# A change to a kernel

A Trainium2 kernel in Tile for eight cores. Each change is traced through the code before it is run; then its result is given, and at the end why.

## The inputs

From the reference program:

~~~python
kernel_name = 'mk_macaron_d1_jaxref_r4_fe6fb5'
~~~

The reference program's inputs, by name, type and shape, before any split over the cores:

~~~text
L0_attn_u: bfloat16 [2, 1024, 512]
L0_attn_W_in: bfloat16 [2320, 512]
L0_attn_conv_w: bfloat16 [1280, 1, 4]
L0_attn_conv_b: bfloat16 [1280]
L0_attn_dt_bias: bfloat16 [16]
L0_attn_A_log: bfloat16 [16]
L0_attn_D: bfloat16 [16]
L0_attn_norm_w: bfloat16 [1024]
L0_attn_W_out: bfloat16 [512, 1024]
L0_ffn_W_router: bfloat16 [512, 8]
L0_ffn_We_gate: bfloat16 [8, 512, 352]
L0_ffn_We_up: bfloat16 [8, 512, 352]
L0_ffn_We_down: bfloat16 [8, 352, 512]
L0_ffn_Ws_gate: bfloat16 [512, 704]
L0_ffn_Ws_up: bfloat16 [512, 704]
L0_ffn_Ws_down: bfloat16 [704, 512]
~~~

## The kernel

This version passes the check below. Parts that the changes do not touch are left out, as marked.

~~~python
import contextlib
import numpy as np
import ml_dtypes
import concourse.bass as bass
import concourse.tile as tile
from concourse import mybir
# ... lines 7 to 12 stand in the diff
NE, DE, DS, D = 8, 352, 704, 512
HALO = 4
CAP = 96
EC = 3
T1 = 256 + HALO
GROUPS = [list(range(8))]
def input_shard_spec():
    return {}
def kernel(tc, ins, outs):
    nc = tc.nc
    out = outs[0]
    u = ins["L0_attn_u"][:, :, :].rearrange("b s d -> (b s) d")
# ... lines 25 to 38 stand in the diff
        q = r % 4
        msk[r * P:(r + 1) * P, 0] = 0.0 if q == 0 else 1.0
        for k in range(3):
            msk[r * P:(r + 1) * P, 1 + k] = 1.0 if k < q else 0.0
        msk[r * P:(r + 1) * P, 4] = i < 64
        msk[r * P:(r + 1) * P, 5] = i >= 64
    msk_d = nc.inline_tensor(msk, name="msk")
    pid = nc.partition_id()
    with tc.sbuf_pool(name="w", bufs=1) as W, \
            tc.sbuf_pool(name="a", bufs=1) as A, \
            tc.psum_pool(name="ps", bufs=4) as PS:
        def wk(shape, dt=F32):
            return PS.tile(shape, dt, tag="wk", name="wk")
        def acc(shape, dt=F32):
            return PS.tile(shape, dt, tag="acc", name="acc")
        def warm(n):
            pw_ = wk([P, P])
            for _ in range(n):
                tc.keep_in_program_order(nc.tensor.matmul(pw_[:], lhsT=ident, rhs=ident, start=True, stop=True))
        stage = contextlib.ExitStack()
        L2 = stage.enter_context(tc.sbuf_pool(name="l2", bufs=1))
        f1s = contextlib.ExitStack()
        F1 = f1s.enter_context(tc.sbuf_pool(name="f1", bufs=1))
        H1 = f1s.enter_context(tc.sbuf_pool(name="h1", bufs=3))
        x_h = F1.tile([HALO, D], BF, name="x_h")
        x_m = F1.tile([P, 2, D], BF, name="x_m")
# ... lines 65 to 76 stand in the diff
        su = W.tile([P, 4, DS], BF, name="su")
        sd = W.tile([P, 6, D], BF, name="sd")
        eg = W.tile([P, 4, NE * DE + 32], BF, name="eg")
        eu = W.tile([P, 4, NE * DE + 32], BF, name="eu")
        ed = W.tile([P, NE * EC, D], BF, name="ed")
        nc.vector.memset(eg[:, :, NE * DE:], 0.0)
        nc.vector.memset(eu[:, :, NE * DE:], 0.0)
        wsg = ins["L0_ffn_Ws_gate"][:, :].rearrange("(k p) h -> p k h", p=P)
        wsu = ins["L0_ffn_Ws_up"][:, :].rearrange("(k p) h -> p k h", p=P)
        for a0, a1 in ((0, 256), (256, DS)):
            nc.sync.dma_start(out=sg[:, :, a0:a1], in_=wsg[:, :, a0:a1])
            nc.sync.dma_start(out=su[:, :, a0:a1], in_=wsu[:, :, a0:a1])
# ... lines 89 to 93 left out
        winT = W.tile([P, 4, 2320], BF, name="winT")
        woT = W.tile([P, 8, D], BF, name="woT")
        mk = W.tile([P, 6], F32, name="mk")
        cw = W.tile([P, 10, 4], BF, name="cw")
        cbias = W.tile([P, 10], BF, name="cbias")
        nw = W.tile([P, 8], BF, name="nw")
        hp = W.tile([1, 48], BF, name="hp")
        for e in range(NE):
            nc.sync.dma_start(out=eg[:, :, e * DE:(e + 1) * DE], in_=weg[e].rearrange("(k p) h -> p k h", p=P))
            nc.sync.dma_start(out=eu[:, :, e * DE:(e + 1) * DE], in_=weu[e].rearrange("(k p) h -> p k h", p=P))
            nc.sync.dma_start(out=ed[:, e * EC:e * EC + 2, :], in_=wed[e, 0:256, :].rearrange("(m p) d -> p m d", p=P))
            nc.sync.dma_start(out=ed[0:96, e * EC + 2, :], in_=wed[e, 256:352, :])
            if e == 1:
                nc.sync.dma_start(out=mk[:], in_=msk_d[bass.ds(pid * P, P), :])
# ... lines 108 to 110 left out
                for j, nm in enumerate(("L0_attn_dt_bias", "L0_attn_A_log", "L0_attn_D")):
                    nc.sync.dma_start(out=hp[:, j * 16:(j + 1) * 16], in_=ins[nm][:].rearrange("(o k) -> o k", o=1))
        for r0, r1 in ((1024, 2320), (0, 1024)):
            nc.sync.dma_start_transpose(out=winT[:, :, r0:r1], in_=W_in[r0:r1, :])
        nc.sync.dma_start_transpose(out=woT[:], in_=W_out[:, :])
        nhalf = W.tile([P, 4], F32, name="nhalf")
        nc.vector.memset(nhalf[:], -0.5)
        phase = {"load": None, "acts": []}
        def nosync(later, earlier):
            tc.add_manual_dep(later.ins, earlier.ins.name,
                              mybir.DependencyInfo(mybir.DependencyClass.NoSync, mybir.DependencyReason.DATA), reason="table set")
        def tset(name):
            ld = nc.scalar.preload_act_table_set(name)
            for a_ in phase["acts"]:
                nosync(ld, a_)
            phase["load"], phase["acts"] = ld, []
        def act(*args, **kw):
            a_ = nc.scalar.activation(*args, **kw)
            nosync(a_, phase["load"])
            phase["acts"].append(a_)
            return a_
        SILU, EXPS = "silu_and_others", "natural_log_exp_and_others"
# ... lines 133 to 145 stand in the diff
            two = F.tile([P, n, 8], F32, name="two_" + tag)
            nc.vector.memset(two[:], -3.0e38)
            for j in range(n):
                nc.vector.max(top[:, j, :], lg[:, j, :])
            ex = F.tile([P, n, NE], F32, name="ex_" + tag)
            nc.vector.tensor_tensor(ex[:], lg[:], top[:, :, 0:1].to_broadcast([P, n, NE]), OP.subtract)
            th = F.tile([P, n, NE], F32, name="th_" + tag)
            act(th[:], ex[:], AF.Tanh, scale=0.5)
            yield
            nc.vector.tensor_copy(two[:, :, 0:2], top[:, :, 0:2])
            for j in range(n):
# ... lines 157 to 163 stand in the diff
            nc.vector.scalar_tensor_tensor(ex[:], th[:], 1.0, ex[:], OP.add, OP.mult)
            sm = F.tile([P, n], F32, name="sm_" + tag)
            nc.vector.tensor_reduce(sm[:], ex[:], AX.X, OP.add)
            yield
            nc.vector.reciprocal(sm[:], sm[:])
            nc.vector.tensor_tensor(sel[:], sel[:], ex[:], OP.mult)
            if len(cmb) == 1:
                nc.vector.tensor_tensor(cmb[0][:], sel[:], sm[:, :].unsqueeze(2).to_broadcast([P, n, NE]), OP.mult)
            else:
                nc.vector.tensor_tensor(sel[:], sel[:], sm[:, :].unsqueeze(2).to_broadcast([P, n, NE]), OP.mult)
# ... lines 174 to 179 stand in the diff
            chunks.append((sg, su, m * P, w_, sd[:w_, m, :], []))
        for m in range(NE * EC):
            e, j = divmod(m, EC)
            w_ = min(P, DE - j * P)
            chunks.append((eg, eu, e * DE + j * P, w_, ed[:w_, m, :], [(0, w_, e)]))
        NCH = len(chunks)
        def ffn(H, xT, T, cbr, seq, down, hdt, late_ok=False):
            pend = []
            for item in seq:
                if callable(item):
                    item()
                    continue
                ci, (a0, a1) = item
                g_, u_, c0, w_, dw, segs = chunks[ci]
                n = a1 - a0
                pg, pu = wk([P, n]), wk([P, n])
                for k in range(4):
                    nc.tensor.matmul(pg[:w_, :], lhsT=g_[:, k, c0:c0 + w_], rhs=xT[:, k, a0:a1], start=k == 0, stop=k == 3)
                for k in range(4):
                    nc.tensor.matmul(pu[:w_, :], lhsT=u_[:, k, c0:c0 + w_], rhs=xT[:, k, a0:a1], start=k == 0, stop=k == 3)
                if late_ok and a0 == P:
                    h_ = H.tile([P, P], BF, tag=f"hl{ci}", bufs=1, name="s_")
                else:
                    h_ = H.tile([P, T], hdt if segs else BF, tag="s" if segs else "h2", name="s_")
                act(h_[:w_, :n], pg[:w_, :], AF.Silu)
                nc.vector.tensor_tensor(h_[:w_, :n], h_[:w_, :n], pu[:w_, :], OP.mult)
                if segs:
                    h2 = H.tile([P, T], BF, tag="h2", name="h2")
                    for p0, p1, e in reversed(segs):
                        nc.vector.tensor_tensor(h2[0:p1, :n], h_[0:p1, :n], cbr[0:p1, e, a0:a1], OP.mult)
                    h_ = h2
                pend.append((ci, h_, w_, dw, a0, a1))
                if len(pend) > 1:
# ... lines 213 to 231 stand in the diff
        nc.vector.memset(mv[:], 1.0)
        for j, (ap, r) in enumerate(rows1):
            st = F1.tile([P, 6], F32, name=f"st{j}")
            nc.vector.bn_stats(st[:r], ap)
            nc.vector.bn_aggr(mv[:r, j, :], st[:r])
        rs = F1.tile([P, 3], F32, name="rs")
        nc.vector.tensor_scalar_add(rs[:], mv[:, :, 1], 1e-5)
        rsqrt_pow(rs[:], rs[:], 3)
        xrT = F1.tile([P, 4, T1], BF, name="xrT")
        xT = F1.tile([P, 4, T1], BF, name="xT")
        def tp(dst, rows, tiles, T, eng):
            for hf in range(2):
                pt = wk([P, 2, T], BF)
                for kk in range(2):
                    k = hf * 2 + kk
                    for ap, (c0, n) in zip(rows, tiles):
                        nc.tensor.transpose(pt[:, kk, c0:c0 + n], ap[:n, k * P:(k + 1) * P], ident[:n, :n])
                if eng[hf] == "v":
                    nc.vector.tensor_copy(dst[:, 2 * hf:2 * hf + 2, :], pt[:])
                else:
                    nc.scalar.copy(dst[:, 2 * hf:2 * hf + 2, :], pt[:])
        nA = HALO + P
        poA = [acc([P, 2, nA]) for _ in range(2)]
        poB = acc([P, 4, P])
        zrow = F1.tile([1, 512], BF, name="zrow")
        nc.vector.memset(zrow[:], 0.0)
        for p_ in (poA[0][:], poA[1][:], poB[:]):
            n_ = p_.shape[1] * p_.shape[2]
            nc.tensor.matmul(p_.rearrange("p a b -> p (a b)"), lhsT=ones[0:1, :], rhs=zrow[:, :n_], start=True, stop=False)
        warm(12)
        tp(xrT, [ap for ap, _ in rows1], t1, T1, "aa")
        warm(8)
        xns = []
        for j, (ap, r) in enumerate(rows1):
            xn = F1.tile([P, D], BF, name=f"xn{j}")
            nc.vector.tensor_scalar(xn[:r], ap, mv[:r, j, 0:1], rs[:r, j:j + 1], OP.subtract, OP.mult)
            xns.append(xn)
        tp(xT, xns, t1, T1, "va")
        pl = wk([P, 4, NE])
        for j, (c0, r) in enumerate(t1):
            for k in range(4):
                nc.tensor.matmul(pl[:r, j, :], lhsT=xrT[:, k, c0:c0 + r], rhs=wr[:, k, :], start=k == 0, stop=k == 3)
# ... lines 274 to 280 stand in the diff
            cs = F1.tile([P, NE], F32, name="cs")
            nc.vector.tensor_copy(cs[:], pl[:, 3, :])
            nm = F1.tile([P, 3], F32, name="nm")
            nc.vector.tensor_scalar_mul(nm[:], mv[:, :, 0], -1.0)
            for j, (c0, r) in enumerate(t1):
# ... lines 286 to 292 stand in the diff
        cbf = W.tile([P, 10], F32, name="cbf")
        nwf = W.tile([P, 8], F32, name="nwf")
        identf = W.tile([P, P], F32, name="identf")
        dg = W.tile([P, 10, 4, P], BF, name="dg")
        dD = W.tile([P, 8, P], BF, name="dD")
        def to_cols(dst, src):
            v = src.rearrange("p k (j two) -> p k j two", two=2)
            nc.vector.tensor_scalar_mul(dst, v[:, :, :, 0], mk[:, 4:5])
            nc.vector.scalar_tensor_tensor(dst, v[:, :, :, 1], mk[:, 5:6], dst, OP.mult, OP.add)
        def setup():
            php = wk([P, 48])
            nc.tensor.matmul(php[:], lhsT=ones[0:1, :], rhs=hp[:], start=True, stop=True)
            nc.vector.tensor_copy(hpb[:], php[:])
            to_cols(Dcol[:], hpb[:, 32:48].unsqueeze(1))
            nc.gpsimd.tensor_copy(cwf[:], cw[:])
            nc.gpsimd.tensor_copy(cbf[:], cbias[:])
            nc.gpsimd.tensor_copy(nwf[:], nw[:])
            nc.gpsimd.tensor_copy(identf[:], ident)
            for k in (8, 0, 1, 2, 3, 4, 5, 6, 7, 9):
                for t in range(4):
                    nc.gpsimd.tensor_scalar_mul(dg[:, k, t, :], ident, cwf[:, k, t:t + 1])
            for j in range(8):
                nc.gpsimd.tensor_scalar_mul(dD[:, j, :], ident, Dcol[:, 0, j:j + 1])
# ... lines 316 to 333 stand in the diff
                    nc.tensor.matmul(poA[k // 2][:, k % 2, 0:HALO], lhsT=x_h[:, kx], rhs=ident2[:HALO, :HALO], start=False, stop=False)
                    nc.tensor.matmul(poB[:, k, :], lhsT=x_m[:, 1, kx], rhs=ident2, start=False, stop=False)
# ... lines 336 to 344 stand in the diff
        x1T, x1lo = x1HL[:, 0], x1HL[:, 1]
        def ln2_part(b):
            c0, n = (0, nA) if b == 0 else (nA, P)
            src = [poA[0][:], poA[1][:]] if b == 0 else [poB[:, 0:2, :], poB[:, 2:4, :]]
            cl = slice(c0, c0 + n)
            nc.vector.tensor_scalar_mul(x1T[:, 0:2, cl], src[0], 0.5)
            nc.scalar.mul(x1T[:, 2:4, cl], src[1], 0.5)
            pm = wk([P, n])
            for k in range(4):
                nc.tensor.matmul(pm[:], lhsT=onesd, rhs=x1T[:, k, cl], start=k == 0, stop=k == 3)
            yield
            for hf in range(2):
                ks = slice(2 * hf, 2 * hf + 2)
                nc.vector.tensor_tensor(xcs[:, 0, ks, cl], x1T[:, ks, cl], pm[:].unsqueeze(1).to_broadcast([P, 2, n]), OP.subtract)
                nc.scalar.square(xcs[:, 1, ks, cl], xcs[:, 0, ks, cl])
            yield
            pv = wk([P, 2])
            grp = [(0, HALO + b * P, P)] + ([(1, 0, HALO)] if b == 0 else [])
# ... lines 363 to 365 left out
            rv = L2.tile([P, 2], F32, name=f"rv{b}")
            if b == 0:
                nc.vector.memset(rv[:], 1.0)
            for j, t0, r in grp:
                nc.vector.tensor_scalar_add(rv[:r, j:j + 1], pv[:r, j:j + 1], 1e-5)
            ng = len(grp)
            pw = rsqrt_pow(rv[:, :ng], rv[:, :ng], ng)
            if b == 0:
                nc.vector.tensor_scalar_mul(rv[:, 1:2], rv[:, 1:2], mk[:, 0:1])
            yield
            pr = wk([P, n])
            for j, t0, r in grp:
                nc.tensor.matmul(pr[:, t0 - c0:t0 - c0 + r], lhsT=rv[:r, j:j + 1].to_broadcast([r, P]), rhs=identf[:r, :r],
                                 start=True, stop=True)
            xo = nc.vector.tensor_tensor(xn2T[:, :, cl], xcs[:, 0, :, cl], pr[:].unsqueeze(1).to_broadcast([P, 4, n]), OP.mult)
            yield pw, xo
            for hf in range(2):
                ks = slice(2 * hf, 2 * hf + 2)
# ... lines 384 to 394 stand in the diff
        tset(EXPS)
        Aneg = MB.tile([P, 16], F32, name="Aneg")
        act(Aneg[:], hpb[:, 16:32], AF.Exp)
        dts = MB.tile([P, 2, 16], F32, name="dts")
        a_bf = MB.tile([P, 2, 16], BF, name="a_bf")
        al = [MB.tile([P, 16, P], BF, name=f"al{c}", tag=f"al{c}") for c in range(2)]
        def dt_part(c):
            pdt = wk([P, 16])
            for k in range(4):
                nc.tensor.matmul(pdt[:], lhsT=xn2T[:, k, HALO + c * P:HALO + (c + 1) * P], rhs=winT[:, k, 2304:2320],
                                 start=k == 0, stop=k == 3)
            dtr = MB.tile([P, 16], F32, name=f"dtr{c}")
            nc.vector.tensor_tensor(dtr[:], pdt[:], hpb[:, 0:16], OP.add)
# ... lines 408 to 411 left out
            nc.vector.scalar_tensor_tensor(dts[:, c, :], dtr[:], 0.0, ab[:], OP.max, OP.add)
            nc.vector.scalar_tensor_tensor(a_bf[:, c, :], dts[:, c, :], -1.0, Aneg[:], OP.mult, OP.mult)
        def al_part(c):
            for hs, eng in ((slice(0, 8), nc.gpsimd), (slice(8, 16), nc.vector)):
                eng.tensor_tensor(al[c][:, hs], sgt.unsqueeze(1).to_broadcast([P, 8, P]),
                                  a_bf[:, c, hs].unsqueeze(2).to_broadcast([P, 8, P]), OP.mult)
        xbc = MB.tile([P, 10, T1], BF, name="xbc", tag="xbc")
        def in_part(b):
            cl = slice(0, nA) if b == 0 else slice(nA, T1)
            n = cl.stop - cl.start
            for gi, (k0, k1) in enumerate(((8, 10), (0, 3), (3, 6), (6, 8))):
                px = wk([P, k1 - k0, n])
# ... lines 424 to 429 left out
                else:
                    nc.scalar.copy(xbc[:, k0:k1, cl], px[:])
# ... lines 432 to 473 left out
        inc0 = cc.remote_dma_broadcast_einops(evt[:], tot[:], remote_sem=cc.sems[0], repeat="R p f -> S p R f")
# ... lines 475 to 478 left out
        for _ in range(3):
# ... lines 480 to 499 left out
        def conv(k, dst):
            pb = wk([P, 256])
# ... lines 502 to 536 left out
        for g in range(2):
            gs = slice(512 * g, 512 * (g + 1))
            for j in range(4 * g, 4 * g + 4):
                conv(j, xsT[:, j, :])
            pt = acc([P, 2, 4, P], BF)
# ... lines 542 to 546 left out
        pt = wk([P, 2, P], BF)
# ... lines 548 to 550 left out
        for g in range(2):
# ... lines 552 to 560 left out
            incs.append(cc.remote_dma_broadcast_einops(every[g][:].rearrange("p r j n -> p r (j n)"),
                                                       pay[g][:].rearrange("p j n -> p (j n)"),
                                                       remote_sem=cc.sems[1 + g], repeat="R p f -> S p R f"))
        def xd(c):
            for g in range(2):
                gs = slice(512 * g, 512 * (g + 1))
# ... lines 567 to 577 left out
        G = MB.tile([P, 2, P], BF, name="G")
# ... lines 579 to 603 left out
        yo = MB.tile([P, 8, P], BF, name="yo", tag="X0")
# ... lines 605 to 611 left out
        for c in range(2):
            cs_ = slice(c * P, (c + 1) * P)
            for g in range(2):
                gs = slice(4 * g, 4 * g + 4)
                py = acc([P, 4, P])
# ... lines 617 to 630 left out
        for c in range(2):
            pt = wk([P, 4, P])
# ... lines 633 to 649 left out
        x2 = L2.tile([P, 2, D], F32, name="x2", tag="x1z")
        def mix(c):
            cs_ = slice(c * P, (c + 1) * P)
            for g in range(2):
                gs = slice(4 * g, 4 * g + 4)
# ... lines 655 to 661 left out
        def proj(c):
# ... lines 663 to 668 left out
            nc.vector.tensor_scalar(rr[:, c:c + 1], pss[:], 1.0 / 1024, 1e-5, OP.mult, OP.add)
            rsqrt_pow(rr[:, c:c + 1], rr[:, c:c + 1], 1)
            nc.vector.scalar_tensor_tensor(x2[:, c, :], px[:], rr[:, c:c + 1], x1[:, c, :], OP.mult, OP.add)
# ... lines 672 to 679 left out
        F2 = stage.enter_context(tc.sbuf_pool(name="f2", bufs=1, reuse_waits="tile"))
        H2 = stage.enter_context(tc.sbuf_pool(name="h2", bufs=3, reuse_waits="tile"))
        t2 = [(0, P), (P, P)]
        xl3 = F2.tile([P, 4, 256], BF, name="xl3")
        x3 = L2.tile([P, 2, 1024], BF, name="x3", tag="x1HL")
        xT3 = x3[:, 0].rearrange("p (k t) -> p k t", k=4)
        xn3 = [x3[:, 1, c * D:(c + 1) * D] for c in range(2)]
        xf3 = [F2.tile([P, D], F32, name=f"xf3{c}") for c in range(2)]
        xlo = [F2.tile([P, D], BF, name=f"xlo{c}") for c in range(2)]
        def ln3_a(c):
            nc.vector.bn_stats(st3[:, c, :], x2[:, c, :])
# ... lines 691 to 693 left out
        def t3(dst, row, c, eng):
            pt = wk([P, 4, P], BF)
            for k in range(4):
                nc.tensor.transpose(pt[:, k, :], row[:, k * P:(k + 1) * P], ident)
            if eng == "v":
                nc.vector.tensor_copy(dst[:, :, c * P:(c + 1) * P], pt[:])
            else:
                nc.scalar.copy(dst[:, :, c * P:(c + 1) * P], pt[:])
        def ln3_b(c):
            nc.vector.tensor_scalar(xn3[c], x2[:, c, :], mv3[:, c, 0:1], rs3[:, c:c + 1], OP.subtract, OP.mult)
            t3(xT3, xn3[c], c, "a")
        def ln3_c(c):
# ... lines 706 to 717 stand in the diff
            yield
            ln3_c(1)
            t3(xl3, xlo[1], 1, "a")
            yield
            pl = wk([P, 2, NE])
            for j, (c0, r) in enumerate(t2):
                for hl, xx in enumerate((xT3, xl3)):
                    for k in range(4):
                        nc.tensor.matmul(pl[:, j, :], lhsT=xx[:, k, c0:c0 + P], rhs=wr[:, k, :],
# ... lines 727 to 802 stand in the diff
        def down_half(v, ci, hc, w_, dw):
            nc.tensor.matmul(pf1[v][:], lhsT=hc, rhs=dw[:, v * 256:(v + 1) * 256], start=ci == 0, stop=ci == 5)
        def down2(ci, h_, w_, dw, a0, a1):
            if a0 == 0:
                nc.tensor.matmul(pf0[:], lhsT=h_[:w_, 0:P], rhs=dw, start=ci == 0, stop=False)
            if a1 == 256:
                args = (ci, h_[:w_, P - a0:256 - a0], w_, dw)
                down_half(0, *args)
                if ci >= LATE:
                    late.append(args)
# ... lines 813 to 818 left out
        fin0 = F2.tile([P, D], BF, name="fin0")
        fin1 = [F2.tile([P, 256], BF, name=f"fin1{v}") for v in range(2)]
        all0 = F2.tile([P, 8, D], BF, name="all0")
        all1 = [F2.tile([P, 8, 256], BF, name=f"all1{v}") for v in range(2)]
        ov = out[:, :, :].rearrange("b s d -> (b s) d").rearrange("(r c p) d -> c p r d", c=2, p=P)
        LATE = 3
        seq2 = [(0, (0, P)), lambda: ln3_b(1), (1, (0, P)), step(r2), (0, (P, 256)), (2, (0, P)), step(r2),
                (1, (P, 256)), step(r2), (3, (0, P)), step(r2), (2, (P, 256)), step(r2), (4, (0, P)), step(r2), (5, (0, P)), step(r2)]
        with tc.collective(replica_groups=GROUPS, shared_outs=[all0[:], all1[0][:], all1[1][:]], sems=3) as cc:
# ... lines 828 to 848 stand in the diff
                    down_half(1, *args)
                nc.vector.scalar_tensor_tensor(fin1[v][:], pf1[v][:], 0.5, x2[:, 1, v * 256:(v + 1) * 256], OP.mult, OP.add)
            parts = [(fin0, all0, ov[0])] + [(fin1[v], all1[v], ov[1][:, :, v * 256:(v + 1) * 256]) for v in range(2)]
            for arm in tc.SwitchCoreId([mybir.EngineType.Pool, mybir.EngineType.SP], n=256):
                rank = arm.logical % 8
                if rank == 0:
                    cc.wait_entry_barrier(synchronizes=[all0[:]])
                    for fin, _, o_ in parts:
                        nc.sync.dma_start(out=o_[:, 0, :], in_=fin[:])
                    for n_, (_, al_, o_) in enumerate(parts):
                        cc.wait_inc(cc.sems[n_], 4 * 8 + 3 * 16, acquire=[al_[:]])
                        nc.sync.dma_start(out=o_[:, 1:8, :], in_=al_[:, 1:8, :])
                else:
                    peer = get_cc_xor_peer_info(arm.logical, rank, node_id_4=arm.node_id_4)
                    for n_, (fin, al_, _) in enumerate(parts):
                        cc.remote_dma(al_[:, rank, :], fin[:], remote_sem=cc.sems[n_], pid=peer.peer_pid,
                                      routing_id=peer.peer_routing_id, dma_engine_mask=peer.peer_dma_mask)
        stage.close()
~~~

## The check

Each version is built for the chip and then run in the instruction-level simulator with its race detector on. The run must end, and the outputs must be finite and agree with the reference within bounds. A version can fail by a data race, a semaphore race, a deadlock, NaN or inf, wrong values, a read of memory that it has not written, or a refusal by the build. The simulator fills memory that was never written with NaN and refuses most reads of bytes that still belong to an earlier tile. Tile gives a tile its slot at its first write; tiles of one tag take their slots in the order in which the code first writes them, while other ready work may be reordered; a deadlock over slots is found when the kernel is built.

## Change 1, to the kernel above

~~~diff
--- before.py
+++ after.py
@@ -7,6 +7,7 @@
 from concourse.replica_groups import get_cc_xor_peer_info
 F32 = mybir.dt.float32
 BF = mybir.dt.bfloat16
+I32 = mybir.dt.int32
 AF = mybir.ActivationFunctionType
 OP = mybir.AluOpType
 AX = mybir.AxisListType
@@ -25,14 +26,16 @@
     W_in, W_out = ins["L0_attn_W_in"], ins["L0_attn_W_out"]
     P = 128
     i = np.arange(P)
-    cst = np.zeros((P, 8 * P), np.float32)
+    cst = np.zeros((P, 8 * P + NE * HALO), np.float32)
     cst[:, 0:128] = np.eye(P)
     cst[:, 256:384] = (i[:, None] <= i[None, :])
     cst[:, 384:512] = 1.0
     cst[:, 512:640] = (i[:, None] > i[None, :])
     cst[:, 640:768] = 1.0 / D
     cst[:, 768:896] = 2.0 * np.eye(P)
-    cst[:, 896:1024] = i[None, :] + 1.0
+    cst[:, 896:992] = i[None, :CAP] + 1.0
+    cst[:, 992:996] = 1000.0
+    cst[CAP:CAP + HALO, 1024:] = np.tile(np.eye(HALO), (1, NE))
     cst_d = nc.inline_tensor(cst.astype(ml_dtypes.bfloat16), name="cst")
     msk = np.zeros((8 * P, 6), np.float32)
     for r in range(8):
@@ -65,12 +68,13 @@
         for c in range(2):
             nc.sync.dma_start(out=x_m[:, c, :], in_=u[bass.ds(pid * 256 + c * P, P), :])
         nc.sync.dma_start(out=x_h[:], in_=u[bass.ds((pid * 256 + 2048 - HALO) % 2048, HALO), :])
-        cb_t = W.tile([P, 8 * P], BF, name="cb_t")
+        cb_t = W.tile([P, 8 * P + NE * HALO], BF, name="cb_t")
         nc.scalar.dma_start(out=cb_t[:], in_=cst_d[:, :])
         ident, ident0 = cb_t[:, 0:128], cb_t[:, 0:256]
         tri, ones, trio = cb_t[:, 256:384], cb_t[:, 384:512], cb_t[:, 256:512]
         sgt, onesd, ident2 = cb_t[:, 512:640], cb_t[:, 640:768], cb_t[:, 768:896]
-        slots = cb_t[:, 896:896 + CAP]
+        slots = cb_t[:, 896:896 + CAP + HALO]
+        hslot = cb_t[0:CAP + HALO, 1024:1024 + NE * HALO]
         wr = W.tile([P, 4, NE], BF, name="wr")
         nc.scalar.dma_start(out=wr[:], in_=ins["L0_ffn_W_router"][:, :].rearrange("(k p) e -> p k e", p=P))
         sg = W.tile([P, 4, DS], BF, name="sg")
@@ -133,13 +137,6 @@
         tset(SILU)
         def rsqrt_pow(dst, src, n):
             return nc.gpsimd.tensor_tensor(dst, src, nhalf[:src.shape[0], :n], OP.pow)
-        def cbr_expert(cbr, cmbs, e, tiles, T):
-            pb = wk([P, T])
-            for j, (c0, r) in enumerate(tiles):
-                for n_, cmb in enumerate(cmbs):
-                    nc.tensor.matmul(pb[:, c0:c0 + r], lhsT=cmb[:r, j, e:e + 1].to_broadcast([r, P]), rhs=ident[:r, :r],
-                                     start=n_ == 0, stop=n_ == len(cmbs) - 1)
-            nc.scalar.copy(cbr[:, e, :], pb[:])
         def route(F, lg, n, tag, cmb, mask=None):
             top = F.tile([P, n, 8], F32, name="top_" + tag)
             sel = F.tile([P, n, NE], F32, name="sel_" + tag)
@@ -157,7 +154,7 @@
                 nc.vector.match_replace(sel[:, j, :], two[:, j, :], lg[:, j, :], -3.0e38)
             nc.vector.tensor_tensor(sel[:], sel[:], lg[:], OP.not_equal)
             if mask is not None:
-                nc.vector.tensor_copy(mask[:], sel[:])
+                nc.vector.tensor_copy(mask[:], sel[:, 0:2, :])
             yield
             nc.vector.tensor_scalar(ex[:], th[:], -1.0, 1.0, OP.mult, OP.add)
             nc.vector.reciprocal(ex[:], ex[:])
@@ -174,6 +171,131 @@
                 nc.vector.tensor_copy(cmb[0][:], sel[:])
                 nc.vector.tensor_tensor(cmb[1][:], sel[:], cmb[0][:], OP.subtract)
             yield
+        hselw = W.tile([HALO, CAP + HALO], BF, name="hselw")
+        nc.vector.memset(hselw[:], 0.0)
+        nc.vector.tensor_copy(hselw[:, CAP:], ident[:HALO, :HALO])
+        hsel = hselw[:]
+        class Moe:
+            def __init__(self, F, H, halo, xn, xT, cmb, sdt, tag):
+                self.F, self.H, self.halo, self.xn, self.xT, self.cmb, self.sdt = F, H, halo, xn, xT, cmb, sdt
+                self.w = w = CAP + halo
+                self.msk = F.tile([P, 2, NE], BF, name="msk" + tag)
+                self.q = F.tile([P, 2, NE], BF, name="q" + tag)
+                self.G = [F.tile([P, NE, w], BF, name=f"G{c}" + tag) for c in range(2)]
+                self.S = F.tile([w, NE, halo + 256], BF, name="S" + tag)
+                self.gate = F.tile([w, NE], F32, name="gate" + tag)
+                self.xg = F.tile([P, 4, NE, w], BF, name="xg" + tag)
+                self.m1 = F.tile([1, 1], F32, name="m1" + tag)
+                self.flag = F.tile([1, 1], I32, name="flag" + tag)
+                if halo:
+                    for k in range(4):
+                        nc.vector.tensor_copy(self.xg[:, k, :, CAP:], xT[:, k, 0:halo].unsqueeze(1).to_broadcast([P, NE, halo]))
+                    nc.vector.tensor_copy(self.S[:, :, 0:halo], hslot.rearrange("p (e t) -> p e t", e=NE))
+            def place(self):
+                msk, w = self.msk, self.w
+                pq = wk([P, 3, NE])
+                nc.tensor.matmul(pq[:, 0, :], lhsT=tri, rhs=msk[:, 0, :], start=True, stop=True)
+                nc.tensor.matmul(pq[:, 1, :], lhsT=ones, rhs=msk[:, 0, :], start=True, stop=False)
+                nc.tensor.matmul(pq[:, 1, :], lhsT=tri, rhs=msk[:, 1, :], start=False, stop=True)
+                for c in range(2):
+                    nc.tensor.matmul(pq[:, 2, :], lhsT=ones, rhs=msk[:, c, :], start=c == 0, stop=c == 1)
+                nc.vector.tensor_tensor(self.q[:], pq[:, 0:2, :], msk[:], OP.mult)
+                for c in range(2):
+                    nc.vector.tensor_tensor(self.G[c][:], slots[:, :w].unsqueeze(1).to_broadcast([P, NE, w]),
+                                            self.q[:, c, :].unsqueeze(2).to_broadcast([P, NE, w]), OP.is_equal)
+                nc.vector.tensor_reduce(self.m1[:], pq[0:1, 2, :], AX.X, OP.max)
+                nc.vector.tensor_scalar(self.flag[:], self.m1[:], float(CAP), None, OP.is_gt)
+            def gather(self, hf):
+                es = slice(4 * hf, 4 * hf + 4)
+                for k in range(4):
+                    px_ = wk([P, 4, self.w])
+                    for c in range(2):
+                        nc.tensor.matmul(px_[:].rearrange("p e s -> p (e s)"), lhsT=self.xn[c][:, k * P:(k + 1) * P],
+                                         rhs=self.G[c][:, es, :].rearrange("p e s -> p (e s)"), start=c == 0, stop=c == 1)
+                    if k % 2:
+                        nc.vector.tensor_copy(self.xg[:, k, es, 0:CAP], px_[:, :, 0:CAP])
+                    else:
+                        nc.scalar.copy(self.xg[:, k, es, 0:CAP], px_[:, :, 0:CAP])
+            def gates(self):
+                pg_ = wk([self.w, NE])
+                n = 2 * len(self.cmb)
+                for e in range(NE):
+                    srcs = [(self.G[c][:, e, :], cmb[:, c, e:e + 1]) for cmb in self.cmb for c in range(2)]
+                    if self.halo:
+                        srcs += [(hsel, cmb[:HALO, 2, e:e + 1]) for cmb in self.cmb]
+                    for i_, (l_, r_) in enumerate(srcs):
+                        nc.tensor.matmul(pg_[:, e:e + 1], lhsT=l_, rhs=r_, start=i_ == 0, stop=i_ == len(srcs) - 1)
+                nc.vector.tensor_copy(self.gate[:], pg_[:])
+            def sT(self, hf):
+                pt = wk([self.w, 4, 2, P], BF)
+                for e in range(4):
+                    for c in range(2):
+                        nc.tensor.transpose(pt[:, e, c, :], self.G[c][:, 4 * hf + e, :], ident)
+                nc.scalar.copy(self.S[:, 4 * hf:4 * hf + 4, self.halo:], pt[:].rearrange("p e c t -> p e (c t)"))
+            def ups(self, e, exact):
+                pg, pu = wk([P, EC, self.w]), wk([P, EC, self.w])
+                for po, w in ((pg, eg), (pu, eu)):
+                    for j in range(EC):
+                        c0, m = e * DE + j * P, min(P, DE - j * P) if exact else P
+                        for k in range(4):
+                            nc.tensor.matmul(po[:m, j, :], lhsT=w[:, k, c0:c0 + m], rhs=self.xg[:, k, e, :], start=k == 0, stop=k == 3)
+                s_ = self.H.tile([P, EC, self.w], self.sdt, tag="es", name="es")
+                h_ = self.H.tile([P, EC, self.w], BF, tag="eh", name="eh")
+                for m, js in ((P, slice(0, 2)), (DE - 2 * P, slice(2, 3))) if exact else ((P, slice(0, EC)),):
+                    act(s_[:m, js], pg[:m, js], AF.Silu)
+                    nc.vector.tensor_tensor(h_[:m, js], s_[:m, js], pu[:m, js], OP.mult)
+                return h_
+            def downs(self, e, h_):
+                py = wk([self.w, D])
+                for j in range(EC):
+                    w_ = min(P, DE - j * P)
+                    self.pin = nc.tensor.matmul(py[:], lhsT=h_[:w_, j, :], rhs=ed[:w_, e * EC + j, :], start=j == 0, stop=j == EC - 1)
+                y_ = self.H.tile([self.w, D], BF, tag="ey", name="ey")
+                nc.scalar.mul(y_[:], py[:], self.gate[:, e:e + 1])
+                return y_
+            def overflow(self, add):
+                F, H = self.F, self.H
+                rv = nc.values_load(self.flag[:], min_val=0, max_val=1)
+                with tc.If(rv != 0):
+                    go = F.tile([P, 2, NE], F32, name="go")
+                    gs = F.tile([P, 2, NE], F32, name="gs")
+                    nc.vector.tensor_copy(gs[:], self.cmb[0][:, 0:2, :])
+                    for cmb in self.cmb[1:]:
+                        nc.vector.tensor_tensor(gs[:], gs[:], cmb[:, 0:2, :], OP.add)
+                    nc.vector.tensor_scalar(go[:], self.q[:], float(CAP), None, OP.is_gt)
+                    nc.vector.tensor_tensor(go[:], go[:], gs[:], OP.mult)
+                    with tc.For_i(0, NE, 1) as e:
+                        ho = []
+                        for j in range(EC):
+                            w_ = min(P, DE - j * P)
+                            pg, pu = wk([P, 256]), wk([P, 256])
+                            for po, w in ((pg, eg), (pu, eu)):
+                                for k in range(4):
+                                    nc.tensor.matmul(po[:w_, :], lhsT=w[:, k, bass.ds(e * DE + j * P, w_)], rhs=self.xT[:, k, self.halo:],
+                                                     start=k == 0, stop=k == 3)
+                            s_ = H.tile([P, 256], self.sdt, tag="os", bufs=1, name="os")
+                            h_ = H.tile([P, 256], BF, tag=f"oh{j}", bufs=1, name="oh")
+                            nc.scalar.activation(s_[:w_, :], pg[:w_, :], AF.Silu)
+                            nc.vector.tensor_tensor(h_[:w_, :], s_[:w_, :], pu[:w_, :], OP.mult)
+                            ho.append((h_, w_))
+                        for c in range(2):
+                            py = wk([P, D])
+                            for j, (h_, w_) in enumerate(ho):
+                                nc.tensor.matmul(py[:], lhsT=h_[:w_, c * P:(c + 1) * P],
+                                                 rhs=ed[:w_, bass.ds(e * EC + j, 1), :].rearrange("p o d -> p (o d)"), start=j == 0, stop=j == EC - 1)
+                            add(c, py, go[:, c, bass.ds(e, 1)])
+            def run(self, scat, exact):
+                hs, ys = {}, {}
+                for e in range(NE):
+                    hs[e] = self.ups(e, exact)
+                    if e >= 1:
+                        ys[e - 1] = self.downs(e - 1, hs.pop(e - 1))
+                    if e >= 2:
+                        scat(e - 2, ys.pop(e - 2))
+                def prev():
+                    ys[e] = self.downs(e, hs.pop(e))
+                    scat(e - 1, ys.pop(e - 1))
+                return prev, lambda: scat(e, ys.pop(e))
         chunks = []
         for m in range(6):
             w_ = min(P, DS - m * P)
@@ -213,19 +335,6 @@
                     down(*pend.pop(0))
             while pend:
                 down(*pend.pop(0))
-        def with_cbr(seq, cbr_of):
-            first = {6 + e * EC: [e] for e in range(NE)}
-            done, res = set(), []
-            for it in seq:
-                if not callable(it):
-                    ahead = min(it[0] + (it[0] >= 6), NCH - 1)
-                    for ci in range(6, ahead + 1):
-                        if ci in first and ci not in done:
-                            done.add(ci)
-                            for e in first[ci]:
-                                res.append(lambda e=e: cbr_of(e))
-                res.append(it)
-            return res
         t1 = [(HALO, P), (HALO + P, P), (0, HALO)]
         rows1 = [(x_m[:, 0, :], P), (x_m[:, 1, :], P), (x_h[:], HALO)]
         mv = F1.tile([P, 3, 2], F32, name="mv")
@@ -274,7 +383,7 @@
         for k in range(4):
             nc.tensor.matmul(pl[:, 3, :], lhsT=ones, rhs=wr[:, k, :], start=k == 0, stop=k == 3)
         cmb1 = [F1.tile([P, 3, NE], BF, name=f"cmb1{i_}") for i_ in range(2)]
-        cbr1 = F1.tile([P, NE, T1], F32, name="cbr1")
+        moe1 = Moe(F1, H1, HALO, xns, xT, cmb1, F32, "1")
         def router1():
             lg = F1.tile([P, 3, NE], F32, name="lg1")
             nc.vector.memset(lg[:], 0.0)
@@ -286,7 +395,23 @@
                 nc.vector.scalar_tensor_tensor(lg[:r, j, :], cs[:r], nm[:r, j:j + 1], pl[:r, j, :], OP.mult, OP.add)
             yield
             nc.vector.tensor_tensor(lg[:], lg[:], rs[:, :].unsqueeze(2).to_broadcast([P, 3, NE]), OP.mult)
-            yield from route(F1, lg, 3, "1", cmb1)
+            rt = route(F1, lg, 3, "1", cmb1, moe1.msk)
+            next(rt)
+            yield
+            next(rt)
+            moe1.place()
+            yield
+            for _ in rt:
+                pass
+            yield
+            moe1.gather(0)
+            yield
+            moe1.gates()
+            moe1.sT(0)
+            yield
+            moe1.gather(1)
+            moe1.sT(1)
+            yield
         hpb = W.tile([P, 48], F32, name="hpb")
         Dcol = W.tile([P, 1, 8], F32, name="Dcol")
         cwf = W.tile([P, 10, 4], F32, name="cwf")
@@ -316,18 +441,13 @@
         st3 = A.tile([P, 2, 6], F32, name="st3")
         mv3 = A.tile([P, 2, 2], F32, name="mv3")
         rs3 = A.tile([P, 2], F32, name="rs3")
-        SPL = NCH - 7
-        seqs = [(ci, (0, T1)) for ci in range(SPL)] + [(ci, (0, nA)) for ci in range(SPL, NCH)] + \
-            [(ci, (nA, T1)) for ci in range(SPL, NCH)]
         def down1(ci, h_, w_, dw, a0, a1):
             for k in range(4):
                 lw_ = dw[:, k * P:(k + 1) * P]
                 if a0 == 0:
-                    nc.tensor.matmul(poA[k // 2][:, k % 2, :], lhsT=lw_, rhs=h_[:w_, 0:nA], start=False,
-                                     stop=ci == NCH - 1 and k % 2 == 1)
+                    nc.tensor.matmul(poA[k // 2][:, k % 2, :], lhsT=lw_, rhs=h_[:w_, 0:nA], start=False, stop=False)
                 if a1 == T1:
-                    nc.tensor.matmul(poB[:, k, :], lhsT=lw_, rhs=h_[:w_, nA - a0:T1 - a0], start=False,
-                                     stop=ci == NCH - 1 and k == 3)
+                    nc.tensor.matmul(poB[:, k, :], lhsT=lw_, rhs=h_[:w_, nA - a0:T1 - a0], start=False, stop=ci == 5 and k == 3)
                 if ci == 0:
                     kx = slice(k * P, (k + 1) * P)
                     nc.tensor.matmul(poA[k // 2][:, k % 2, HALO:], lhsT=x_m[:, 0, kx], rhs=ident2, start=False, stop=False)
@@ -336,9 +456,20 @@
         r1 = router1()
         def step(g):
             return lambda: next(g, None)
-        seq1 = with_cbr(seqs, lambda e: cbr_expert(cbr1, cmb1, e, t1, T1))
-        for n_, at in enumerate((1, 3, 5, 7, 9)):
-            seq1.insert(at, step(r1))
+        def scat1(e, y_):
+            for k in range(4):
+                m_ = nc.tensor.matmul(poA[k // 2][:, k % 2, :], lhsT=y_[:, k * P:(k + 1) * P], rhs=moe1.S[:, e, 0:nA], start=False,
+                                      stop=e == NE - 1 and k % 2 == 1)
+                if k == 0:
+                    nosync(m_, moe1.pin)
+            for k in range(4):
+                nc.tensor.matmul(poB[:, k, :], lhsT=y_[:, k * P:(k + 1) * P], rhs=moe1.S[:, e, nA:T1], start=False, stop=False)
+        def over1(c, py, go):
+            yo = H1.tile([P, D], F32, tag="yo", bufs=1, name="yo")
+            nc.vector.tensor_scalar_mul(yo[:], py[:], go)
+            for k in range(4):
+                dst = poA[k // 2][:, k % 2, HALO:] if c == 0 else poB[:, k, :]
+                nc.tensor.matmul(dst, lhsT=yo[:, k * P:(k + 1) * P], rhs=identf[:], start=False, stop=False)
         x1HL = L2.tile([P, 2, 4, T1], BF, name="x1HL", tag="x1HL")
         xcs = L2.tile([P, 2, 4, T1], BF, name="xcs", tag="xcs")
         xn2T = L2.tile([P, 4, T1], BF, name="xn2T")
@@ -384,11 +515,18 @@
                 s_ = src[hf][:, :, HALO:] if b == 0 else src[hf]
                 m_ = slice(HALO + b * P, HALO + (b + 1) * P)
                 nc.vector.scalar_tensor_tensor(x1lo[:, ks, m_], s_, 0.5, x1T[:, ks, m_], OP.mult, OP.subtract)
-        seq1.insert(12, setup)
+        LATE1 = 3
+        seq1 = []
+        for ci in range(6):
+            seq1 += [(ci, (0, T1 if ci < LATE1 else nA)), step(r1)]
         gA, gB = ln2_part(0), ln2_part(1)
-        for at in (5, 4, 3, 1):
-            seq1.insert(len(seq1) - at, step(gA))
-        ffn(H1, xT, T1, cbr1, seq1, down1, F32)
+        ffn(H1, xT, T1, None, seq1 + [setup], down1, F32)
+        for _ in r1:
+            pass
+        moe1.overflow(over1)
+        prev, last1 = moe1.run(scat1, True)
+        tail = [(ci, (nA, T1)) for ci in range(LATE1, 6)]
+        ffn(H1, xT, T1, None, [prev, tail[0], last1, step(gA), tail[1], step(gA), tail[2], step(gA), step(gA)], down1, F32)
         f1s.close()
         mbs = contextlib.ExitStack()
         MB = mbs.enter_context(tc.sbuf_pool(name="mb", bufs=1, reuse_waits="tile"))
@@ -706,12 +844,7 @@
             nc.vector.tensor_scalar(xf3[c][:], x2[:, c, :], mv3[:, c, 0:1], rs3[:, c:c + 1], OP.subtract, OP.mult)
             nc.vector.tensor_tensor(xlo[c][:], xf3[c][:], xn3[c], OP.subtract)
         cmb2 = [F2.tile([P, 2, NE], BF, name="cmb2")]
-        msk2 = F2.tile([P, 2, NE], BF, name="msk2")
-        q2 = F2.tile([P, 2, NE], BF, name="q2")
-        G2 = [F2.tile([P, NE, CAP], BF, name=f"G2{c}") for c in range(2)]
-        ST2 = F2.tile([CAP, NE, 2, P], BF, name="ST2")
-        gate2 = F2.tile([CAP, NE], F32, name="gate2")
-        xg2 = F2.tile([P, 4, NE, CAP], BF, name="xg2")
+        moe2 = Moe(F2, H2, 0, xn3, xT3, cmb2, BF, "2")
         def router2():
             ln3_c(0)
             t3(xl3, xlo[0], 0, "a")
@@ -727,76 +860,30 @@
                                          start=hl == 0 and k == 0, stop=hl == 1 and k == 3)
             lg = F2.tile([P, 2, NE], F32, name="lg2")
             nc.vector.tensor_copy(lg[:], pl[:])
-            rt = route(F2, lg, 2, "2", cmb2, msk2)
+            rt = route(F2, lg, 2, "2", cmb2, moe2.msk)
             next(rt)
             yield
             next(rt)
-            pq = wk([P, 2, NE])
-            nc.tensor.matmul(pq[:, 0, :], lhsT=tri, rhs=msk2[:, 0, :], start=True, stop=True)
-            nc.tensor.matmul(pq[:, 1, :], lhsT=ones, rhs=msk2[:, 0, :], start=True, stop=False)
-            nc.tensor.matmul(pq[:, 1, :], lhsT=tri, rhs=msk2[:, 1, :], start=False, stop=True)
-            nc.vector.tensor_tensor(q2[:], pq[:], msk2[:], OP.mult)
-            for c in range(2):
-                nc.vector.tensor_tensor(G2[c][:], slots.unsqueeze(1).to_broadcast([P, NE, CAP]),
-                                        q2[:, c, :].unsqueeze(2).to_broadcast([P, NE, CAP]), OP.is_equal)
-            yield
-            gather(0)
+            moe2.place()
+            yield
+            moe2.gather(0)
             yield
             for _ in rt:
                 pass
             yield
-            gates()
-            for hf in range(2):
-                sT(hf)
-            gather(1)
-            yield
-        def gather(hf):
-            es = slice(4 * hf, 4 * hf + 4)
-            for k in range(4):
-                px_ = wk([P, 4, CAP])
-                for c in range(2):
-                    nc.tensor.matmul(px_[:].rearrange("p e s -> p (e s)"), lhsT=xn3[c][:, k * P:(k + 1) * P],
-                                     rhs=G2[c][:, es, :].rearrange("p e s -> p (e s)"), start=c == 0, stop=c == 1)
-                if k % 2:
-                    nc.vector.tensor_copy(xg2[:, k, es, :], px_[:])
-                else:
-                    nc.scalar.copy(xg2[:, k, es, :], px_[:])
-        def gates():
-            pg_ = wk([CAP, NE])
-            for e in range(NE):
-                for c in range(2):
-                    nc.tensor.matmul(pg_[:, e:e + 1], lhsT=G2[c][:, e, :], rhs=cmb2[0][:, c, e:e + 1], start=c == 0, stop=c == 1)
-            nc.vector.tensor_copy(gate2[:], pg_[:])
-        def sT(hf):
-            pt = wk([CAP, 4, 2, P], BF)
-            for e in range(4):
-                for c in range(2):
-                    nc.tensor.transpose(pt[:, e, c, :], G2[c][:, 4 * hf + e, :], ident)
-            nc.scalar.copy(ST2[:, 4 * hf:4 * hf + 4], pt[:])
-        def ups2(e):
-            pg, pu = wk([P, EC, CAP]), wk([P, EC, CAP])
-            for po, w in ((pg, eg), (pu, eu)):
-                for j in range(EC):
-                    c0 = e * DE + j * P
-                    for k in range(4):
-                        nc.tensor.matmul(po[:, j, :], lhsT=w[:, k, c0:c0 + P], rhs=xg2[:, k, e, :], start=k == 0, stop=k == 3)
-            s_ = H2.tile([P, EC, CAP], BF, tag="es", name="es")
-            act(s_[:], pg[:], AF.Silu)
-            h_ = H2.tile([P, EC, CAP], BF, tag="eh", name="eh")
-            nc.vector.tensor_tensor(h_[:], s_[:], pu[:], OP.mult)
-            return h_
-        def downs2(e, h_):
-            py = wk([CAP, D])
-            for j in range(EC):
-                w_ = min(P, DE - j * P)
-                nc.tensor.matmul(py[:], lhsT=h_[:w_, j, :], rhs=ed[:w_, e * EC + j, :], start=j == 0, stop=j == EC - 1)
-            y_ = H2.tile([CAP, D], BF, tag="ey", name="ey")
-            nc.scalar.mul(y_[:], py[:], gate2[:, e:e + 1])
-            return y_
+            moe2.gates()
+            moe2.sT(0)
+            moe2.sT(1)
+            moe2.gather(1)
+            yield
         def scat2(e, y_):
-            nc.tensor.matmul(pf0[:], lhsT=ST2[:, e, 0, :], rhs=y_[:], start=False, stop=e == NE - 1)
+            nosync(nc.tensor.matmul(pf0[:], lhsT=moe2.S[:, e, 0:P], rhs=y_[:], start=False, stop=e == NE - 1), moe2.pin)
             for v in range(2):
-                nc.tensor.matmul(pf1[v][:], lhsT=ST2[:, e, 1, :], rhs=y_[:, v * 256:(v + 1) * 256], start=False, stop=False)
+                nc.tensor.matmul(pf1[v][:], lhsT=moe2.S[:, e, P:256], rhs=y_[:, v * 256:(v + 1) * 256], start=False, stop=False)
+        goh = F2.tile([P, 1], F32, name="goh")
+        def over2(c, py, go):
+            nc.vector.tensor_scalar_mul(goh[:], go, 0.5)
+            nc.vector.scalar_tensor_tensor(x2[:, c, :], py[:], goh[:], x2[:, c, :], OP.mult, OP.add)
         pf0 = acc([P, 512])
         pf1 = [acc([P, 256]) for _ in range(2)]
         late = []
@@ -828,21 +915,12 @@
             ffn(H2, xT3, 256, None, seq2, down2, BF, late_ok=True)
             for _ in r2:
                 pass
-            hs, ys = {}, {}
-            for e in range(NE):
-                hs[e] = ups2(e)
-                if e >= 1:
-                    ys[e - 1] = downs2(e - 1, hs.pop(e - 1))
-                if e >= 2:
-                    scat2(e - 2, ys.pop(e - 2))
-            e = NE - 1
+            moe2.overflow(over2)
+            prev, last2 = moe2.run(scat2, False)
             tail1 = [(ci, (P, 256)) for ci in range(LATE, 6)]
             def last():
-                scat2(e, ys.pop(e))
+                last2()
                 nc.vector.scalar_tensor_tensor(fin0[:], pf0[:], 0.5, x2[:, 0, :], OP.mult, OP.add)
-            def prev():
-                ys[e] = downs2(e, hs.pop(e))
-                scat2(e - 1, ys.pop(e - 1))
             ffn(H2, xT3, 256, None, [tail1[0], prev, tail1[1], last, tail1[2]], down2, BF, late_ok=True)
             for v in range(2):
                 for args in late if v else ():
~~~

### Trace

1. Hunks in order.
- Constants: `I32`; `cst` grows from 1024 to 1056 columns; columns 896:992 hold 1..96, 992:996 hold 1000, and rows 96..99 of 1024:1056 hold eight 4x4 identities. `cb_t` grows to match; `slots` is 100 wide; `hslot` is new.
- `cbr_expert` goes; `route` copies `sel[:, 0:2, :]` to the mask.
- New `hselw` in W and class `Moe`: tiles in F and H (tags es, eh, ey, os, oh0..2), PSUM tag wk, an If and a For_i.
- `with_cbr` and `cbr1` go; `moe1` and a longer `router1` come in.
- `down1` stops change; `scat1` and `over1` write poA and poB; seq1 is six shared chunks, and a separate `tail` list follows.
- Stage 2: `moe2` replaces the loose helpers; `over2` updates x2; `overflow` runs inside the collective.

2. Constants. `i[None, :CAP] + 1.0` is (1, 96) into (128, 96). `np.tile(np.eye(HALO), (1, NE))` is (4, 32), the width of 1024:1056. In bf16, 1..96 are exact, and 1000 is 1111101000b, seven significant bits, exact. Can a token match slots 96..99? `q` is at most 256, so never. Closed.

3. Shapes in `place`. `pq` is [128, 3, 8], 96 B. Groups run one after another: row 0 is complete before row 1's `start=True` clears bits, and row 2 starts after row 1 is complete. The Trainium skill's PSUM page says the clear removes bits, not data, so rows 0 and 1 survive. `q` takes one PSUM input and one SBUF input, as VectorE allows. The mask is written at `nc.vector.tensor_copy(mask[:], sel[:, 0:2, :])` before the second yield of `route`; `router1` calls `next(rt)` twice before `moe1.place()`. Closed.

4. Gather, stage 1. w = 100; `px_` [P, 4, 100] f32 is 1600 B, under 2048, with N = 400 under 512. The copy takes 0:CAP only, and slots 96..99 of `xg` come from `xT[:, k, 0:halo]` in `__init__`. Is xT written by then? `tp(xT, xns, t1, T1, "va")` precedes `moe1 = Moe(...)`, and t1 places the halo at columns 0..3. Closed.

5. Gates. For e = 0, srcs are two cmb x two c plus two halo entries: six matmuls into column 0, start on the first, stop on the last; e = 1 starts after. `hsel` is [4, 100] with identity at 96..99 and zeros elsewhere, so halo gate t lands on slot 96 + t. The memset covers the rest, and `ident` was loaded earlier by DMA. `cmb` is complete because `for _ in rt: pass` precedes. Closed.

6. S and scatter. `sT` writes [100, 4, 2, 128] bf16, 2048 B, exactly one bank; each transpose has an even, unit-step run. S columns 4.. are covered by hf 0 and 1, columns 0..3 by `hslot`. Rows 0..95 of hslot are zero, so the halo contributes once per expert through rows 96..99. scat1 uses `S[:, e, 0:nA]`, 132 columns, and `S[:, e, nA:T1]`, 128: halo plus tile 0, and tile 1. Widths match poA and poB.

7. `ups` with exact=True. j = 2 writes rows 0..95; the activation reads [:128, 0:2] and [:96, 2:3]; `downs` reads [:96, 2]. No unwritten row is read. With exact=False, the last column is 7*352+256+128 = 2848 = NE*DE+32, padded by the memset. Closed.

8. `run` by hand: e=0 ups; e=1 ups, downs(0); e=2 ups, downs(1), scat(0); e=7 ups, downs(6), scat(5). prev: downs(7), scat(6); last: scat(7). eh holds at most two live tiles of 3, ey two of 3. wk tiles are written in order and each is consumed by ACT or DVE soon after. `nosync(m_, moe1.pin)` points to the latest downs, already earlier in code: no cycle. In the tail, `prev` runs before tail[0] allocates pg and pu. Slots close.

9. Can a slot be held across the If? The first `ffn` drains `pend`, r1 is drained, and setup's `php` is read in setup. `pl` is read in r1's first step, with only the first chunk's pg and pu after it. Only poA and poB (acc tag, 3 of 4) stay live. In stage 2, pf0 and the two pf1 likewise. Closed.

10. Accumulation flags. poA and poB are opened by the zrow matmuls with `start=True`; every later write is `start=False`, so bits are set and values add. poA's stop is now at scat e = 7, k odd; poB's at tail ci = 5. `scat1` e = 7 runs in last1, before the first `step(gA)`, which reads only poA. tail[1] and tail[2] write only poB because a0 = 132, so nothing is missing from poA. x_m and x_h are added at ci == 0 with the full T1 range. The four gA steps match the old count, so the generator sits at `yield pw, xo` as before.

11. Overflow. `flag` is int32 from `is_gt`, 0 or 1, written by DVE from `m1`; `values_load` bounds 0..1. Tokens with q > 96 match no G slot and receive `go`; others get go = 0, so no double count. `identf`, read by over1, is written in setup, which stands at the end of seq1 before `moe1.overflow`. fp32 with fp32 operands in over1 is consistent. over2 changes x2 after ln3's statistics (r2 is drained) and before fin0 and fin1 read it; the 0.5 matches `pf0 * 0.5 + x2`.

12. Builder risks of step 11: `go[:, c, bass.ds(e, 1)]` is a register-offset pointer scalar in over1; `bass.ds` weights serve as stationary operands; an If with a For_i sits inside `tc.collective`; and the `nosync` edges from the table load span the If. The Trainium skill does not say any of these is refused. The loop is bounded 0..7, so its largest slice ends at 7*352+256+96 = 2816, inside 2848; ed's index reaches 23 of 24. `SwitchCoreId` already places control flow inside the collective. These stay a residual risk, not a finding.

13. Activation tables. Silu inside the If uses `nc.scalar.activation` without an edge; it sits between acts tied to the SILU load, and the next `tset(EXPS)` is ordered after the later acts of `run`. Since an If is a unit in scheduling and its wk tiles are first written before those of `run`, the table is right there.

14. Space in F1/H1. Removed: cbr1 8320 B and the fp32 "s" tag, 3 x 1040 = 3120 B. Added: G 3200, S 4160, xg 6400, es 3600, eh 1800, ey 3072, os 1024, oh 1536, yo 2048, small tiles under 500. Net about +16 KB. Printed W tiles come to about 131 KB and L2 about 15 KB; F1 and H1 about 45 KB: roughly 191 KB against some 213,000 bytes usable. W grows by 264 B, F2/H2 by about 2.5 KB. This sum with F1 and H1 is not tight; MB is partly left out.

15. Precision. The expert sum now rounds y to bf16 after gating, where previously h2 was rounded after gating; gathers are one-hot, hence exact. gates adds the high and low parts in fp32. Comparable error; values should hold.

16. Weighing. No certain fault was found. The riskiest new access is the shared poA accumulation spanning shared chunks, the If and the scatter; the zrow start and the stop at e = 7 ahead of `step(gA)` close it. The remaining doubt is builder acceptance of the dynamic operands in the overflow path. The forecast is a pass.

Verdict before the run: it passes the check (chance of passing: 72 in 100).

### Result

The version passed the check.

## Why change 1 passed

A near version read memory that it had not written, or went out of bounds:

~~~text
concourse.bass_interp.WorkerFailure: Worker process crashed during simulation: 1 (exit code 1), 2 (exit code 1), 3 (exit code 1), 4 (exit code 1), 5 (exit code 1), 6 (exit code 1), 7 (exit code 1), 8 (exit code 1)
Worker 1 raised RuntimeError: Attempt to read data for sbuf tensor xn2T_327 (id: 60) accessed memory that's uninitialized
(The other workers' errors are in this exception's `raised`, and on stderr.)
~~~

From that version to this one:

~~~diff
--- before.py
+++ after.py
@@ -527,5 +527,5 @@
         prev, last1 = moe1.run(scat1, True)
         tail = [(ci, (nA, T1)) for ci in range(LATE1, 6)]
-        ffn(H1, xT, T1, None, [prev, tail[0], last1, step(gA), tail[1], step(gA), tail[2], step(gA)], down1, F32)
+        ffn(H1, xT, T1, None, [prev, tail[0], last1, step(gA), tail[1], step(gA), tail[2], step(gA), step(gA)], down1, F32)
         f1s.close()
         mbs = contextlib.ExitStack()
~~~

The place most easily broken is the hand count of generator steps. `ln2_part(0)` has four yields. The first three cover `pm`, `xcs` and `rv`. Only the fourth `next` runs `xo = nc.vector.tensor_tensor(xn2T[:, :, cl], ...)`, which writes columns 0:132, and stops at `yield pw, xo`. The old code inserted `step(gA)` at four places, `(5, 4, 3, 1)`. The new list also holds four: one each after `last1`, `tail[1]` and `tail[2]`, and a second at the end.

The near version held three. It stopped after `rv`, so `xn2T[:, :, 0:132]` had not been written when the list ended. The message names that buffer: `Attempt to read data for sbuf tensor xn2T_327`. It does not name the reader; likely it is `dt_part` or `in_part(0)`. The added `step(gA)` is the whole difference between the versions. The rule comes from the code and the message: whatever a generator writes must be stepped through before the first reader is emitted.

The order of the first step also holds. `last1` issues `scat` for e = 7, whose `stop=e == NE - 1 and k % 2 == 1` ends poA, before `step(gA)` reads it. The tail chunks start at `nA`, so `down1` adds only to poB.

On a chip. No chip run of this version is shown, and a pass in the simulator leaves that open.

The trace in hindsight. The forecast was right. Step 10 decided it: four steps, ending at `yield pw, xo`, with poA complete before the first.

False in step 14: "F2/H2 by about 2.5 KB" is about 2.2 KB (os 512, oh 1536, go and gs 128, plus three one-element tiles). "F1 and H1 about 45 KB": the printed tiles come to about 41 KB. Neither changes the conclusion.

The pass settles step 12's doubt about whether the build accepts the dynamic operands and the If with its loop. It does not show that the overflow arm ran or gave right values; no printed output tells whether any expert exceeded 96 tokens. Steps 12 and 14 rested partly on unknown builder behaviour and left-out lines.

To carry over. When a list that interleaves generator steps with other work is rebuilt, count the yields up to the write that a later reader needs, count the steps issued before that reader, and check that the first step follows the last accumulation it reads.
